# A change to a kernel

A Trainium2 kernel in raw Bass. Each change is traced through the code before it is run; then its result is given, and at the end why.

## The inputs

From the reference program:

~~~python
kernel_name = 'mk_prb_d1_jaxref_r4_6e888b'
~~~

The reference program's inputs, by name, type and shape:

~~~text
L0_attn_x: float32 [8, 1024, 256]
L0_attn_Wq: float32 [256, 256]
L0_attn_bq: float32 [256]
L0_attn_Wk: float32 [256, 256]
L0_attn_bk: float32 [256]
L0_attn_Wv: float32 [256, 256]
L0_attn_bv: float32 [256]
L0_attn_Wo: float32 [256, 256]
L0_attn_bo: float32 [256]
L0_ffn_Wg: float32 [256, 8]
L0_ffn_W1: float32 [8, 256, 352]
L0_ffn_W2: float32 [8, 256, 352]
L0_ffn_W3: float32 [8, 352, 256]
L0_ffn_Ws1: float32 [256, 704]
L0_ffn_Ws2: float32 [256, 704]
L0_ffn_Ws3: float32 [704, 256]
~~~

## The kernel

This version passes the check below. Parts that the changes do not touch are left out, as marked.

~~~python
from contextlib import ExitStack
import numpy as np
import concourse.bass as bass
from concourse import mybir
F32 = mybir.dt.float32
F32R = mybir.dt.float32r
I32 = mybir.dt.int32
U32 = mybir.dt.uint32
ALU = mybir.AluOpType
ACT = mybir.ActivationFunctionType
AX = mybir.AxisListType
P = 128
NB, S, D = 8, 1024, 256
N = NB * S
NH, HD = 16, 16
NE, HE = 8, 352
HC = ((0, 128), (128, 128), (256, 96))
GT = 512
NG = N // GT
NT = N // P
NBLK = (2 * N - NE) // GT + NE
# ... lines 22 to 24 left out
SCALE = float(HD) ** -0.5
EPS = 1e-5
class Program:
    def __init__(self, nc, ctx):
        self.nc, self.ctx = nc, ctx
        self.queues = {e: [] for e in ("tensor", "vector", "scalar", "gpsimd", "sync")}
        self.sems, self.at, self.waited = {}, {}, {}
    def sem(self, name):
        if name not in self.sems:
            self.sems[name] = self.ctx.enter_context(self.nc.semaphore("s_" + name))
            self.at[name] = 0
        return self.sems[name]
    def wait(self, eng, *marks):
        for m in marks:
            if m is None:
                continue
            name, value = m
            if self.waited.get((eng, name), 0) < value:
                self.waited[eng, name] = value
                self.queues[eng].append(lambda e, s=self.sems[name], v=value: e.wait_ge(s, v))
    def put(self, eng, fn, *marks, sig=True):
        self.wait(eng, *marks)
# ... lines 47 to 53 left out
    def dma(self, eng, slot, out, in_, *marks, slow=False):
        self.wait(eng, *marks)
        s = self.sem(slot)
        self.at[slot] += 16
        self.queues[eng].append(
            lambda e: e.dma_start(out, in_, allow_slow_non_contiguous=slow).then_inc(s, 16))
        return slot, self.at[slot]
# ... lines 61 to 68 left out
def build(nc, t, out):
    ctx = ExitStack()
    with ctx:
        pr = Program(nc, ctx)
        put, dma, wait = pr.put, pr.dma, pr.wait
# ... lines 74 to 77 left out
        def sbuf(stack, name, shape, dt=F32):
            return stack.enter_context(nc.sbuf_tensor(name, shape, dt))
        def dram(name, shape):
            return nc.dram_tensor(name, shape, F32).ap()
        ps = ctx.enter_context(nc.psum_tensor("ps", [P, 8, 512], F32))
        Xn = dram("Xn", [N, D])
        QKh = dram("QKh", [2 * D, N])
        QKl = dram("QKl", [2 * D, N])
        Vd = dram("Vd", [N, D])
        Alid = dram("Alid", [2, NH, 2, S])
# ... lines 88 to 91 left out
        def mm(o, l, r, start, stop, *m, sig=False):
            return pe(lambda e: e.matmul(o, l, r, start=start, stop=stop), *m, sig=sig)
        def mm3(o, ks, *m, sig=False, first=True, last=True):
            wait("tensor", *m)
# ... lines 96 to 103 left out
        def transpose(o, in_, *m, sig=False):
            return pe(lambda e: e.transpose(o, in_, ident[:, :]), *m, sig=sig)
        ident = sbuf(ctx, "ident", [P, P])
        WoH, WoL = (sbuf(ctx, n, [P, 2, D], F32R) for n in ("WoH", "WoL"))
        bor = sbuf(ctx, "bor", [P, D])
        Lg = sbuf(ctx, "Lg", [P, NT, NE])
# ... lines 110 to 115 stand in the diff
        mT = sbuf(ctx, "mT", [32, 2, P], F32R)
        xr = sbuf(ctx, "xr", [P, 2, 4, D])
        OPS = sbuf(ctx, "OPS", [P, 12 * S], F32R)
        QO = OPS[:, 0:6 * S].rearrange("p (k h n) -> p k h n", k=3, h=2)
        KO = OPS[:, 6 * S:12 * S].rearrange("p (k h n) -> p k h n", k=3, h=2)
        VB = sbuf(ctx, "VB", [P, 8 * S])
        vb = VB[:, :].rearrange("p (b c n) -> p b c n", b=2, c=8)
        m_ident = dma("sync", "c_ident", ident[:, :], t["c_ident"])
        m_bor = dma("sync", "c_bor", bor[:, :], t["bo"].rearrange("(a n) -> a n", a=1).broadcast_to([P, D]))
        A = ExitStack()
        Wst = sbuf(A, "Wst", [P, 2, 2, D])
# ... lines 127 to 204 stand in the diff
                for j in range(4):
                    tr = transpose(ps[:, banks[c], j * P:(j + 1) * P], src[:, j, c * P:(c + 1) * P],
                                   sig=c == 1 and j == 3)
            b = banks[0]
            a = act(lambda e: e.copy(hi, ps[:, b:b + 2, :]), tr)
            d = dve(lambda e: e.tensor_tensor(lo, ps[:, b:b + 2, :], hi.bitcast(F32), ALU.subtract), a)
            free[banks[0]] = free[banks[1]] = (a, d)
            return tr, (a, d)
        def columns(g):
            k = g % 2
# ... lines 215 to 229 stand in the diff
                                          XH[:, k, c, :], XL[:, k, c, :]) for c in range(2)],
                        *free.get(bank, ()), sig=True)
                a = act(lambda e, o=o, bank=bank: e.activation(qkH[:, k, o, :], ps[:, bank, :], ACT.Identity,
                                                               bias=bqk[:, o:o + 1]), q)
                d = dve(lambda e, o=o, bank=bank: e.scalar_tensor_tensor(
# ... lines 235 to 276 stand in the diff
        wraw = sbuf(B, "wraw", [P, RAW])
        zero = sbuf(B, "zero", [P, D])
        R = B
# ... lines 280 to 286 left out
        tri = sbuf(R, "tri", [P, P])
        onesm = sbuf(R, "onesm", [P, P])
        crow = sbuf(R, "crow", [P, 8 + 16 + NBLK + 1])
        dma("gpsimd", "c_r", tri[:, :], t["c_tri"], *done_a)
        m_cr = dma("gpsimd", "c_r", crow[:, :], t["c_row"])
# ... lines 292 to 302 stand in the diff
            return a.rearrange("p (n u) -> p n u", u=1).broadcast_to([P, NT, NE])
        rev = over_tiles(crow[:, 0:8])
        def tt(o, a, b, op, *m):
# ... lines 306 to 319 left out
        def route():
            wait("vector", *done_a, m_cr)
# ... lines 322 to 388 left out
            m = dve(lambda e, b=b: e.scalar_tensor_tensor(b[:, :, :], over_tiles(cnt["base"][:, :]), float(GT), b[:, :, :],
                                                          ALU.mult, ALU.add), m)
# ... lines 391 to 395 left out
            m = dve(lambda e: e.tensor_copy(slot[:, 0, :], rs["m1"][:, :]), m)
# ... lines 397 to 402 left out
        def scatter_group(g, last=[None, None]):
            k = g % 2
            ld = dma("gpsimd", f"xg{k}", xr[:, k, :, :], xn_v[g], last[k], *done_a)
            wait("gpsimd", ld, routed["slot"], m_zs[0])
            nm = f"sc{k}"
            s = pr.sem(nm)
# ... lines 409 to 425 left out
        m_wraw, m_split, m_wstore = {}, {}, {}
        def load_expert(e):
            w1, w2, w3 = wsource(e)
            wait("gpsimd", *m_split.get(e - 1, ()), m_wz)
# ... lines 430 to 433 left out
        def split_expert(e):
            w = WB[e % 2]
            a = act(lambda q: q.copy(w[:, 0:RAW], wraw[:, :]), m_wraw[e], m_wz, m_wstore.get(e - 2), *done_a)
            b = pool(lambda q: q.tensor_tensor(w[:, RAW:2 * RAW], wraw[:, :], w[:, 0:RAW].bitcast(F32),
                                               ALU.subtract), a)
            m_split[e] = (a, b)
# ... lines 440 to 515 stand in the diff
            b, j = divmod(r, NH // 2)
            wait("tensor", m_exp[r, kc, 0], m_exp[r, kc, 1], m_v[b], *(free[4] if kc == 0 else ()))
            for hh in range(2):
# ... lines 519 to 525 stand in the diff
                m_pv_batch[b] = q
                k2 = r % 2
                a = act(lambda e: e.copy(accs[:, k2, :], ps[:, 4, :]), q, m_acc.get(r - 2), *done_a)
                free[4] = (a,)
                m_pv[r] = a
        m_ot, m_od = {}, {}
        def normalise_heads(r):
            b, j = divmod(r, NH // 2)
            k2 = r % 2
            bank = take()
# ... lines 536 to 592 stand in the diff
                max_rows(r + 1)
            if kc == 0 and r >= 1 and r + 2 < NPAIR:
                load_pair(r + 2)
            if r < NE + 2:
                if kc == 1:
                    load_expert(r)
                if kc == 4:
                    split_expert(r)
                if kc == 7:
# ... lines 602 to 634 stand in the diff
        m_h, m_hfree, m_sg, m_hf = {}, {}, {}, {}
        def gate_up(xh, xl, w, hc, *m):
            h0, hn = HC[hc]
# ... lines 638 to 641 left out
            wait("tensor", *m)
# ... lines 643 to 655 left out
            a2 = act(lambda e: e.copy(HH[0:hn, s, :], hf[0:hn, k, :]), d, m_hfree.get(s))
            d2 = dve(lambda e: e.tensor_tensor(HL[0:hn, s, :], hf[0:hn, k, :], HH[0:hn, s, :].bitcast(F32),
# ... lines 658 to 660 left out
        def down(chunks, extra=()):
            for j in range(4):
                col = slice(j * P, (j + 1) * P)
                ks = []
                for w, hc, n in chunks:
                    hn = HC[hc][1]
                    a = W3_AT + hc * D
                    wait("tensor", *m_h[n])
# ... lines 669 to 675 left out
        m_yr = {}
        xs_v = Xs.rearrange("(b j p) d -> b p j d", p=P, j=4)
        ys_v = Ys.rearrange("(b j p) d -> b p j d", p=P, j=4)
        def gather_weights(b):
            k = b % 3
            wait("gpsimd", m_widx, m_wbfree.get(b - 3), m_wstore[NE + 1], m_wstore[NE], *(done_b if k == 2 else ()))
            nm = f"wb{k}"
            s = pr.sem(nm)
            pr.at[nm] += 16
            pr.queues["gpsimd"].append(lambda e: e.indirect_dma_start(
                WB[k][:, :].bitcast(F32), None, Wd[:, :],
                bass.IndirectOffsetOnAxis(ap=widx[:, b:b + 1], axis=0)).then_inc(s, 16))
            m_wb[b] = (nm, pr.at[nm])
        def load_slots(b):
            m_xr[b] = dma("sync", f"xr{b % 2}", xr[:, b % 2, :, :], xs_v[b], m_xrfree.get(b - 2), *m_scat, m_zs[0])
        def slot_columns(b):
            k = b % 2
            wait("scalar", m_xused.get(b - 2))
            wait("vector", m_xused.get(b - 2))
            m_xrfree[b], m_xcol[b] = to_columns(xr[:, k, :, :], (0, 1), CH[:, k, :, :], CL[:, k, :, :], m_xr[b])
        h_of = {}
        def block_up(b, hc):
            k = b % 2
            h_of[b, hc] = gate_up(CH[:, k, :, :], CL[:, k, :, :], WB[b % 3], hc, *m_xcol[b], m_wb[b])
            m_xused[b] = ("tensor", pr.at["tensor"])
        def block_down(b):
            q = down([(WB[b % 3], hc, h_of[b, hc]) for hc in range(3)])
            m_wbfree[b] = q
            k = b % 2
            a = act(lambda e: e.copy(yr[:, k, :, :].rearrange("p j d -> p (j d)"),
# ... lines 706 to 734 stand in the diff
        base = NBLK
        def load_rows(g):
# ... lines 737 to 746 stand in the diff
        m_ydone = {}
# ... lines 748 to 754 stand in the diff
                pr.at[nm] += 16
                pr.queues["gpsimd"].append(lambda e, c=c, s=s: e.indirect_dma_start(
                    gath[:, j, c, :], None, Ys[:, :],
# ... lines 758 to 764 stand in the diff
            m_xused[base + g] = ("tensor", pr.at["tensor"])
        def shared_down(g):
            q = down([(WB[e], hc, h_of[base + g, e, hc]) for e in range(2) for hc in range(3)],
# ... lines 768 to 770 left out
            wait("vector", q, m_yr.get(base + g - 2), m_prob)
# ... lines 772 to 777 left out
            wait("vector", s1)
# ... lines 779 to 782 left out
            b = pool(lambda e: e.tensor_tensor(xres, xres, bor[:, :].rearrange("p (u d) -> p u d", u=1).broadcast_to(
                [P, 4, D]), ALU.add), m_res[g], m_bor)
# ... lines 785 to 800 stand in the diff
            if g < NG:
                shared_up(g, 0, 1)
# ... lines 803 to 818 left out
        wait("sync", m_out[NG - 1], m_out[NG - 2])
# ... lines 820 to 822 left out
def constants():
    slopes = (1.0 / 2.0 ** (np.arange(NH, dtype=np.float32) / NH)).astype(np.float32)
    k = np.arange(S, dtype=np.float32) - (S - 1)
    alibi = np.stack([slopes[:, None] * k[None, :], slopes[:, None] * -k[None, :]]).astype(np.float32)
    first = (alibi.view(np.uint32) & np.uint32(0xFFFFF000)).view(np.float32)
    alibi = np.stack([first, alibi - first], axis=2)
    tri = np.triu(np.ones((P, P), np.float32), 1)
    row = np.concatenate([8.0 - np.arange(8), 512.0 * np.arange(16), np.arange(NBLK), [0.0]]).astype(np.float32)
    row = np.tile(row[None, :], (P, 1))
    row[:, -1] = np.arange(P)
    return {"c_ident": np.eye(P, dtype=np.float32), "c_alibi": alibi, "c_tri": tri, "c_row": row}
_NAMES = {"L0_attn_x": "x", "L0_attn_Wq": "Wq", "L0_attn_bq": "bq", "L0_attn_Wk": "Wk", "L0_attn_bk": "bk",
          "L0_attn_Wv": "Wv", "L0_attn_bv": "bv", "L0_attn_Wo": "Wo", "L0_attn_bo": "bo", "L0_ffn_Wg": "Wg",
          "L0_ffn_W1": "W1", "L0_ffn_W2": "W2", "L0_ffn_W3": "W3", "L0_ffn_Ws1": "Ws1", "L0_ffn_Ws2": "Ws2",
          "L0_ffn_Ws3": "Ws3"}
def kernel(**inputs):
# ... lines 839 to 851 left out
~~~

## The check

Each version is built for the chip and then run in the instruction-level simulator with its race detector on. The run must end, and the outputs must be finite and agree with the reference within bounds. A version can fail by a data race, a semaphore race, a deadlock, NaN or inf, wrong values, a read of memory that it has not written, or a refusal by the build. The simulator fills memory that was never written with NaN and refuses most reads of bytes that still belong to an earlier tile.

## Change 1, to the kernel above

~~~diff
--- before.py
+++ after.py
@@ -110,6 +110,7 @@
         prob = sbuf(ctx, "prob", [P, 2, NT])
         slot = sbuf(ctx, "slot", [P, 2, NT], I32)
         widx = sbuf(ctx, "widx", [P, NBLK], I32)
+        vst = sbuf(ctx, "vst", [P, 4, D])
         mx = sbuf(ctx, "mx", [P, 2, 2, 8, 2])
         m16 = sbuf(ctx, "m16", [P, 2, 2, 8])
         mneg = sbuf(ctx, "mneg", [P, 2, 2, 2, 8])
@@ -127,78 +128,160 @@
         Wqk = {k: sbuf(A, "W" + k, [P, 2, 2, D], F32R) for k in ("h", "l")}
         Wvst = sbuf(A, "Wvst", [P, 2, D + NE])
         Wv = {k: sbuf(A, "Wv" + k, [P, 2, D + NE], F32R) for k in ("h", "l")}
-        Wost = sbuf(A, "Wost", [P, 2, D])
         bqk = sbuf(A, "bqk", [P, 4])
         bvr = sbuf(A, "bvr", [P, D])
         nhalf = sbuf(A, "nhalf", [P, 4])
-        xt = sbuf(A, "xt", [P, 3, 4, D])
+        xt = sbuf(A, "xt", [P, 4, 4, D])
         stats = sbuf(A, "stats", [P, 2, 4, 6])
         mv = sbuf(A, "mv", [P, 2, 4, 2])
         veps = sbuf(A, "veps", [P, 2, 4])
         rstd = sbuf(A, "rstd", [P, 2, 4])
-        xn = sbuf(A, "xn", [P, 2, 4, D])
+        xn = sbuf(A, "xn", [P, 3, 4, D])
         XH, XL = (sbuf(A, n, [P, 2, 2, GT], F32R) for n in ("XH", "XL"))
         qkH, qkL = (sbuf(A, n, [P, 2, 4, GT], F32R) for n in ("qkH", "qkL"))
-        vs = sbuf(A, "vs", [P, 2, 4, D])
+        vs = sbuf(A, "vs", [P, 2, 4, D + NE])
+        Wost = vs[:, 1, 0:2, 0:D]
         def rows(w):
             return w.rearrange("(c p) n -> p c n", p=P)
         x_v = t["x"].rearrange("b s d -> (b s) d").rearrange("(g j p) d -> g p j d", p=P, j=4)
         m_x, m_norm = {}, {}
         def load_x(g):
-            m_x[g] = dma("sync", f"x{g % 3}", xt[:, g % 3, :, :], x_v[g], m_norm.get(g - 3))
+            m_x[g] = dma("sync", f"x{g % 4}", xt[:, g % 4, :, :], x_v[g], m_norm.get(g - 4))
         load_x(0)
-        load_x(1)
         dma("sync", "c_w", Wst[:, 0, :, :], rows(t["Wq"]))
         dma("sync", "c_w", Wst[:, 1, :, :], rows(t["Wk"]))
         dma("sync", "c_w", Wvst[:, :, 0:D], rows(t["Wv"]))
         dma("sync", "c_w", Wvst[:, :, D:D + NE], rows(t["Wg"]))
-        dma("sync", "c_w", Wost[:, :, :], rows(t["Wo"]))
+        dma("sync", "c_w", Wost, rows(t["Wo"]))
         dma("sync", "c_w", bqk[:, 0:2], t["bq"].rearrange("(m p) -> p m", p=P), slow=True)
         dma("sync", "c_w", bqk[:, 2:4], t["bk"].rearrange("(m p) -> p m", p=P), slow=True)
         m_w = dma("sync", "c_w", bvr[:, :], t["bv"].rearrange("(a n) -> a n", a=1).broadcast_to([P, D]))
+        for g in range(1, 4):
+            load_x(g)
         m_nhalf = pool(lambda e: e.memset(nhalf[:, :], -0.5))
-        m_bq = dve(lambda e: e.tensor_scalar(bqk[:, 0:2], bqk[:, 0:2], SCALE, None, ALU.mult), m_w)
-        a1 = act(lambda e: e.activation(Wqk["h"][:, 0, :, :], Wst[:, 0, :, :], ACT.Copy, scale=SCALE), m_w)
-        a2 = act(lambda e: e.copy(Wqk["h"][:, 1, :, :], Wst[:, 1, :, :]))
-        a3 = act(lambda e: e.copy(Wv["h"][:, :, :], Wvst[:, :, :]))
-        a4 = act(lambda e: e.copy(WoH[:, :, :], Wost[:, :, :]))
-        m_wq = dve(lambda e: e.scalar_tensor_tensor(Wqk["l"][:, 0, :, :], Wst[:, 0, :, :], SCALE,
-                                                    Wqk["h"][:, 0, :, :].bitcast(F32), ALU.mult, ALU.subtract), a1)
-        m_wk = dve(lambda e: e.tensor_tensor(Wqk["l"][:, 1, :, :], Wst[:, 1, :, :],
-                                             Wqk["h"][:, 1, :, :].bitcast(F32), ALU.subtract), a2)
-        m_wv = dve(lambda e: e.tensor_tensor(Wv["l"][:, :, :], Wvst[:, :, :], Wv["h"][:, :, :].bitcast(F32),
-                                             ALU.subtract), a3)
-        m_wo = dve(lambda e: e.tensor_tensor(WoL[:, :, :], Wost[:, :, :], WoH[:, :, :].bitcast(F32),
-                                             ALU.subtract), a4)
-        v0 = pool(lambda e: e.memset(VB[:, :], 0.0))
-        m_vone = pool(lambda e: e.memset(vb.rearrange("p b c (h d) -> p (b c) h d", d=32)[:, :, :, HD:HD + 1], 1.0), v0)
-        k0 = pool(lambda e: e.memset(QO[64:96, :, :, :].bitcast(F32), 1.0), m_vone)
-        k0 = pool(lambda e: e.memset(QO[96:128, :, :, :].bitcast(F32), 0.0), k0)
-        k0 = pool(lambda e: e.memset(KO[64:96, :, :, :].bitcast(F32), 0.0), k0)
-        k0 = pool(lambda e: e.memset(KO[96:128, :, :, :].bitcast(F32), 0.0), k0)
-        k1 = pool(lambda e: e.memset(KO[96:98, :, :, :].bitcast(F32), 1.0), k0)
-        m_opz = dma("gpsimd", "c_one", KO[66:68, :, :, :].bitcast(F32), KO[96:98, :, :, :].bitcast(F32), k1)
         m_alibi = dma("gpsimd", "c_ali", Alid[:, :, :, :], t["c_alibi"])
+        m_pad = [None] * 3
+        def pad(i):
+            m = ("gpsimd", pr.at["gpsimd"])
+            if i == 0:
+                m_pad[0] = pool(lambda e: e.memset(QO[64:96, :, :, :].bitcast(F32), 1.0), m)
+            elif i == 1:
+                pool(lambda e: e.memset(KO[64:96, :, :, :].bitcast(F32), 0.0), m)
+            elif i == 2:
+                m = pool(lambda e: e.memset(KO[96:98, :, :, :].bitcast(F32), 1.0), m)
+                m_pad[1] = dma("sync", "c_one", KO[66:68, :, :, :].bitcast(F32), KO[96:98, :, :, :].bitcast(F32), m)
+            elif i == 3:
+                m_pad[2] = pool(lambda e: e.memset(VB[:, :], 0.0), m)
+            elif i == 4:
+                m_pad[2] = pool(lambda e: e.memset(
+                    vb.rearrange("p b c (h d) -> p (b c) h d", d=32)[:, :, :, HD:HD + 1], 1.0), m_pad[2])
         xn_v = Xn.rearrange("(g j p) d -> g p j d", p=P, j=4)
         v_v = Vd.rearrange("(g j p) n -> g p j n", p=P, j=4)
         m_rstd, m_xnst, m_xev, m_xmm, m_qkst, m_vst, m_tr = {}, {}, {}, {}, {}, {}, {}
         free = {}
-        def layer_stats(g):
+        px = [0]
+        def take():
+            bank = 5 + px[0] % 3
+            px[0] += 1
+            return bank
+        m_wt = {}
+        def split_weights():
+            m_bq = dve(lambda e: e.tensor_scalar(bqk[:, 0:2], bqk[:, 0:2], SCALE, None, ALU.mult), m_w)
+            a1 = act(lambda e: e.activation(Wqk["h"][:, 0, :, :], Wst[:, 0, :, :], ACT.Copy, scale=SCALE), m_w)
+            a2 = act(lambda e: e.copy(Wqk["h"][:, 1, :, :], Wst[:, 1, :, :]))
+            a3 = act(lambda e: e.copy(Wv["h"][:, :, :], Wvst[:, :, :]))
+            a4 = act(lambda e: e.copy(WoH[:, :, :], Wost))
+            m_wq = dve(lambda e: e.scalar_tensor_tensor(Wqk["l"][:, 0, :, :], Wst[:, 0, :, :], SCALE,
+                                                        Wqk["h"][:, 0, :, :].bitcast(F32), ALU.mult, ALU.subtract), a1)
+            m_wk = dve(lambda e: e.tensor_tensor(Wqk["l"][:, 1, :, :], Wst[:, 1, :, :],
+                                                 Wqk["h"][:, 1, :, :].bitcast(F32), ALU.subtract), a2)
+            m_wv = dve(lambda e: e.tensor_tensor(Wv["l"][:, :, :], Wvst[:, :, :], Wv["h"][:, :, :].bitcast(F32),
+                                                 ALU.subtract), a3)
+            m_wo = dve(lambda e: e.tensor_tensor(WoL[:, :, :], Wost, WoH[:, :, :].bitcast(F32),
+                                                 ALU.subtract), a4)
+            m_wt.update(bq=m_bq, qk=(m_wq, m_wk), v=m_wv, o=m_wo)
+        NPAIR = NB * NH // 2
+        m_ops, m_st_last, m_a_last, m_mrow = {}, {}, {}, {}
+        def load_pair(r, part=None):
+            b, j = divmod(r, NH // 2)
+            k = r % 3
+            nm = f"op{k}"
+            at = slice(b * S, (b + 1) * S)
+            if part in (None, 0):
+                wait("sync", m_pad[0], m_pad[1], m_alibi, m_st_last.get(r - 3), m_a_last.get(r - 3), *m_qkst[2 * b], *m_qkst[2 * b + 1])
+            for i in range(4) if part is None else (part,):
+                dst, o, parts, al = ((QO, 0, (QKh, QKl, QKh, QKl), 1), (KO, D, (QKh, QKh, QKl, QKl), 0))[i // 2]
+                for n in (0, 1) if i % 2 == 0 else (2, 3):
+                    dma("sync", nm, dst[16 * n:16 * n + 16, k, :, :].bitcast(F32),
+                        parts[n][o + 32 * j:o + 32 * j + 32, at].rearrange("(h d) n -> d h n", d=HD))
+                if i % 2:
+                    m_ops[r] = dma("sync", nm, dst[64 + 2 * al:66 + 2 * al, k, :, :].bitcast(F32),
+                                   Alid[al, 2 * j:2 * j + 2, :, :].rearrange("h r n -> r h n"))
+        m_mxfree = {}
+        n_unit = [0]
+        def score_max(bank=None):
+            r, u = divmod(n_unit[0], 32)
+            if r == NPAIR:
+                return
+            n_unit[0] += 1
+            hh, i, half = u // 16, (u // 2) % 8, u % 2
+            k = r % 3
+            bank = take() if bank is None else bank
+            q = mm(ps[:, bank, :], QO[0:96, k, hh, i * P:(i + 1) * P], KO[0:96, k, hh, half * GT:(half + 1) * GT],
+                   True, True, m_ops[r], *free.get(bank, ()), sig=True)
+            d = dve(lambda e: e.reduce_max(mx[:, r % 2, hh, i, half:half + 1], ps[:, bank, :], AX.X), q)
+            free[bank] = (d,)
+            if u == 31:
+                m_a_last[r] = q
+                k2 = r % 2
+                m = dve(lambda e: e.tensor_reduce(m16[:, k2, :, :], mx[:, k2, :, :, :], AX.X, ALU.max), d)
+                m1 = act(lambda e: e.activation(mneg[:, k2, :, 0, :].bitcast(F32R), m16[:, k2, :, :], ACT.Copy,
+                                                scale=-1.0), m, m_mxfree.get(r - 2))
+                m_mrow[r] = dve(lambda e: e.scalar_tensor_tensor(mneg[:, k2, :, 1, :], m16[:, k2, :, :], -1.0,
+                                                                 mneg[:, k2, :, 0, :], ALU.mult, ALU.subtract), m1)
+        m_max = {}
+        def max_rows(r, bank=None):
+            k2 = r % 2
+            bank = take() if bank is None else bank
+            q = transpose(ps[0:32, bank, 0:P], mneg[:, k2, :, :, :].rearrange("p h l i -> p (h l i)"),
+                          m_mrow[r], m_ident, *free[bank], sig=True)
+            m_mxfree[r] = q
+            d = act(lambda e: e.copy(mT[:, k2, :], ps[0:32, bank, 0:P]), q, m_max.get(r - 2))
+            free[bank] = (d,)
+            for hh in range(2):
+                m_max[r] = dma("sync", f"mx{k2}", QO[96:98, r % 3, hh, :].bitcast(F32).rearrange("l (i n) -> l i n", n=P),
+                               mT[16 * hh:16 * hh + 16, k2, :].bitcast(F32), d)
+        m_v, m_vst2, m_pv_batch = {}, {}, {}
+        v_rows = Vd.rearrange("(b f c p) n -> b f p c n", p=P, c=4, f=2)
+        def load_v(b, f):
+            i = 2 * b + f
+            ld = dma("gpsimd", "vst", vst[:, :, :], v_rows[b, f], m_vst2.get(i - 1), m_vst[2 * b + f])
+            m_v[b] = m_vst2[i] = pool(lambda e: e.tensor_copy(
+                vb[:, b % 2, 4 * f:4 * f + 4, :].rearrange("p c (h d) -> p c h d", d=32)[:, :, :, 0:HD],
+                vst[:, :, :].rearrange("p c (h d) -> p c h d", d=HD)), ld, m_pad[2], m_pv_batch.get(b - 2))
+        def layer_stats(g, half):
             k = g % 2
-            for j in range(4):
-                s = dve(lambda e, j=j: e.bn_stats(stats[:, k, j, :], xt[:, g % 3, j, :]), m_x[g])
-            for j in range(4):
-                s = dve(lambda e, j=j: e.bn_aggr(mv[:, k, j, :], stats[:, k, j, :]), s if j == 0 else None)
-            s = dve(lambda e: e.tensor_scalar(veps[:, k, :], mv[:, k, :, 1], EPS, None, ALU.add), s)
-            m_rstd[g] = pool(lambda e: e.tensor_tensor(rstd[:, k, :], veps[:, k, :], nhalf[:, :], ALU.pow), s, m_nhalf)
-        def normalise(g):
+            for j in (2 * half, 2 * half + 1):
+                s = dve(lambda e, j=j: e.bn_stats(stats[:, k, j, :], xt[:, g % 4, j, :]), m_x[g])
+            if half:
+                wait("vector", s)
+                for j in range(4):
+                    s = dve(lambda e, j=j: e.bn_aggr(mv[:, k, j, :], stats[:, k, j, :]))
+                s = dve(lambda e: e.tensor_scalar(veps[:, k, :], mv[:, k, :, 1], EPS, None, ALU.add), s)
+                m_rstd[g] = pool(lambda e: e.tensor_tensor(rstd[:, k, :], veps[:, k, :], nhalf[:, :], ALU.pow),
+                                 s, m_nhalf, ("gpsimd", pr.at["gpsimd"]))
+        def normalise(g, half):
             k = g % 2
-            wait("vector", m_rstd[g], m_tr.get(g - 2), m_xnst.get(g - 2))
-            for j in range(4):
-                s = dve(lambda e, j=j: e.tensor_scalar(xn[:, k, j, :], xt[:, g % 3, j, :], mv[:, k, j, 0:1],
+            n = g % 3
+            wait("vector", m_rstd[g], m_tr.get(g - 3), m_xnst.get(g - 3))
+            for j in (2 * half, 2 * half + 1):
+                s = dve(lambda e, j=j: e.tensor_scalar(xn[:, n, j, :], xt[:, g % 4, j, :], mv[:, k, j, 0:1],
                                                        rstd[:, k, j:j + 1], ALU.subtract, ALU.mult))
-            m_norm[g] = s
-            m_xnst[g] = dma("sync", f"xn{k}", xn_v[g], xn[:, k, :, :], s)
+            if half:
+                m_norm[g] = s
+                m_xnst[g] = dma("sync", f"xn{n}", xn_v[g], xn[:, n, :, :], s)
+                if g + 2 >= 4 and g + 2 < NG:
+                    load_x(g + 2)
         def to_columns(src, banks, hi, lo, *m):
             wait("tensor", m_ident, *m, *free.get(banks[0], ()), *free.get(banks[1], ()))
             for c in range(2):
@@ -215,15 +298,15 @@
             b = 2 * k
             wait("scalar", *m_xmm.get(g - 2, ()))
             wait("vector", *m_xmm.get(g - 2, ()))
-            m_tr[g], m_xev[g] = to_columns(xn[:, k, :, :], (b, b + 1), XH[:, k, :, :], XL[:, k, :, :], m_norm[g])
+            m_tr[g], m_xev[g] = to_columns(xn[:, g % 3, :, :], (b, b + 1), XH[:, k, :, :], XL[:, k, :, :], m_norm[g])
         ring_a = [0]
-        def project(g):
+        def project(g, fills):
             k = g % 2
-            wait("tensor", *m_xev[g], m_wq, m_wk, m_wv)
-            wait("scalar", *m_qkst.get(g - 2, ()), m_bq)
-            wait("vector", *m_qkst.get(g - 2, ()), m_vst.get(g - 2), m_w)
+            wait("tensor", *m_xev[g], *m_wt["qk"], m_wt["v"])
+            wait("scalar", *m_qkst.get(g - 2, ()), m_vst.get(g - 2), m_wt["bq"], m_wt["o"])
+            wait("vector", *m_qkst.get(g - 2, ()), m_w)
             for o in range(4):
-                bank = 4 + ring_a[0] % 4
+                bank = 4 + ring_a[0] % 3
                 ring_a[0] += 1
                 w, m0 = o // 2, (o % 2) * P
                 q = mm3(ps[:, bank, :], [(Wqk["h"][:, w, c, m0:m0 + P], Wqk["l"][:, w, c, m0:m0 + P],
@@ -235,42 +318,74 @@
                     qkL[:, k, o, :], ps[:, bank, :], bqk[:, o:o + 1], qkH[:, k, o, :].bitcast(F32),
                     ALU.add, ALU.subtract), a)
                 free[bank] = (a, d)
+                fills[o]()
             at = slice(g * GT, (g + 1) * GT)
             s1 = dma("sync", f"qh{k}", QKh.rearrange("(o p) n -> p o n", p=P)[:, :, at], qkH[:, k, :, :].bitcast(F32), a)
             s2 = dma("sync", f"ql{k}", QKl.rearrange("(o p) n -> p o n", p=P)[:, :, at], qkL[:, k, :, :].bitcast(F32), d)
             m_qkst[g] = (s1, s2)
             for j in range(4):
-                bank = 4 + ring_a[0] % 4
+                bank = 4 + ring_a[0] % 3
                 ring_a[0] += 1
                 q = mm3(ps[:, bank, 0:D + NE], [(XH[:, k, c, j * P:(j + 1) * P], XL[:, k, c, j * P:(j + 1) * P],
                                                  Wv["h"][:, c, :], Wv["l"][:, c, :]) for c in range(2)],
                         *free.get(bank, ()), sig=True)
-                d = dve(lambda e, j=j, bank=bank: e.tensor_tensor(
-                    vs[:, k, j, :], ps[:, bank, 0:D], bvr[:, :], ALU.add), q)
-                d2 = dve(lambda e, j=j, bank=bank: e.tensor_copy(Lg[:, 4 * g + j, :], ps[:, bank, D:D + NE]))
-                free[bank] = (d, d2)
+                a = act(lambda e, j=j, bank=bank: e.copy(vs[:, k, j, :], ps[:, bank, 0:D + NE]), q)
+                free[bank] = (a,)
+                fills[4 + j]()
             m_xmm[g] = (q,)
-            m_vst[g] = dma("sync", f"vs{k}", v_v[g], vs[:, k, :, :], d)
-            return d2
-        layer_stats(0)
-        normalise(0)
+            wait("gpsimd", ("gpsimd", pr.at["gpsimd"]))
+            m = pool(lambda e: e.tensor_copy(Lg[:, 4 * g:4 * g + 4, :], vs[:, k, :, D:D + NE]), a)
+            d = pool(lambda e: e.tensor_tensor(
+                vs[:, k, :, 0:D], vs[:, k, :, 0:D],
+                bvr[:, :].rearrange("p (u d) -> p u d", u=1).broadcast_to([P, 4, D]), ALU.add), m_w)
+            m_vst[g] = dma("sync", f"vs{k}", v_v[g], vs[:, k, :, 0:D], d)
+            return m
+        AHEAD = 44
+        FIRST = NG - AHEAD // 4
+        layer_stats(0, 0)
+        layer_stats(0, 1)
+        layer_stats(1, 0)
+        layer_stats(1, 1)
+        for half in range(2):
+            normalise(0, half)
         columns(0)
+        split_weights()
+        pad(0)
+        layer_stats(2, 0)
+        for half in range(2):
+            normalise(1, half)
+        layer_stats(2, 1)
         for g in range(NG):
+            if g + 3 < NG:
+                layer_stats(g + 3, 0)
+            if g + 2 < NG:
+                normalise(g + 2, 0)
             if g + 1 < NG:
-                layer_stats(g + 1)
-                if g + 2 < NG:
-                    load_x(g + 2)
-                normalise(g + 1)
                 columns(g + 1)
-            m_lg = project(g)
+            fills = [lambda: None] * 8
+            if g + 2 < NG:
+                fills[1] = lambda g=g: normalise(g + 2, 1)
+            if g + 3 < NG:
+                fills[3] = lambda g=g: layer_stats(g + 3, 1)
+            if g >= FIRST:
+                fills[0] = fills[2] = fills[5] = fills[7] = lambda: score_max(7)
+            pad(g + 1)
+            m_lg = project(g, fills)
+            if g in (4, 5):
+                load_v(0, g - 4)
+            if g == FIRST + 8:
+                max_rows(0, 7)
+            if 2 <= g < 6:
+                for i in (0, 1) if g % 2 == 0 else (2, 3):
+                    load_pair(g // 2 - 1, i)
         done_a = [m_lg, *m_qkst[NG - 1], *m_qkst[NG - 2], m_vst[NG - 1], m_vst[NG - 2],
-                  m_xnst[NG - 1], m_xnst[NG - 2], *m_xmm[NG - 1], m_wo, m_w]
+                  m_xnst[NG - 1], m_xnst[NG - 2], m_xnst[NG - 3], *m_xmm[NG - 1], m_wt["o"], m_w]
         A.close()
         B = ExitStack()
+        NPT = 8
+        pta = sbuf(B, "pta", [P, NPT // 2, S])
         WB = [sbuf(B, f"WB{i}", [P, 2 * RAW], F32R) for i in range(2)]
-        NPT = 8
-        pt = sbuf(B, "pt", [P, NPT, S])
-        vst = sbuf(B, "vst", [P, 4, D])
+        ptb = sbuf(B, "ptb", [P, NPT // 2, S])
         accs = sbuf(B, "accs", [P, 2, GT])
         rc = sbuf(B, "rc", [P, 2, 4, 4])
         ot = sbuf(B, "ot", [P, 8, D])
@@ -292,11 +407,6 @@
         m_ones = pool(lambda e: e.memset(onesm[:, :], 1.0), *done_a)
         m_zero = pool(lambda e: e.memset(zero[:, :], 0.0))
         m_wz = pool(lambda e: e.memset(wraw[:, W3_AT + 2 * D:RAW], 0.0))
-        px = [0]
-        def take():
-            bank = 5 + px[0] % 3
-            px[0] += 1
-            return bank
         def over_tiles(a):
             return a.rearrange("p (u e) -> p u e", u=1).broadcast_to([P, NT, NE])
         def over_experts(a):
@@ -440,76 +550,26 @@
         def store_expert(e):
             m_wstore[e] = dma("gpsimd", f"wst{e % 2}", Wd[e * P:(e + 1) * P, :], WB[e % 2][:, :].bitcast(F32),
                               *m_split[e])
-        NPAIR = NB * NH // 2
-        m_ops, m_st_last, m_a_last, m_mrow = {}, {}, {}, {}
-        def load_pair(r):
-            b, j = divmod(r, NH // 2)
-            k = r % 3
-            wait("sync", m_opz, m_alibi, m_st_last.get(r - 3), m_a_last.get(r - 3), *m_qkst[2 * b], *m_qkst[2 * b + 1])
-            nm = f"op{k}"
-            at = slice(b * S, (b + 1) * S)
-            for dst, o, parts, al in ((QO, 0, (QKh, QKl, QKh, QKl), 1), (KO, D, (QKh, QKh, QKl, QKl), 0)):
-                for i, src in enumerate(parts):
-                    r0 = o + 32 * j
-                    dma("sync", nm, dst[16 * i:16 * i + 16, k, :, :].bitcast(F32),
-                        src[r0:r0 + 32, at].rearrange("(h d) n -> d h n", d=HD))
-                last = dma("sync", nm, dst[64 + 2 * al:66 + 2 * al, k, :, :].bitcast(F32),
-                           Alid[al, 2 * j:2 * j + 2, :, :].rearrange("h r n -> r h n"))
-            m_ops[r] = last
-        m_v, m_vst2, m_pv_batch = {}, {}, {}
-        v_rows = Vd.rearrange("(b f c p) n -> b f p c n", p=P, c=4, f=2)
-        def load_v(b, f):
-            i = 2 * b + f
-            ld = dma("gpsimd", "vst", vst[:, :, :], v_rows[b, f], m_vst2.get(i - 1), *done_a)
-            m_v[b] = m_vst2[i] = pool(lambda e: e.tensor_copy(
-                vb[:, b % 2, 4 * f:4 * f + 4, :].rearrange("p c (h d) -> p c h d", d=32)[:, :, :, 0:HD],
-                vst[:, :, :].rearrange("p c (h d) -> p c h d", d=HD)), ld, m_vone, m_pv_batch.get(b - 2))
-        m_mxfree = {}
-        def score_max(r, u):
-            hh, i, half = u // 16, (u // 2) % 8, u % 2
-            k = r % 3
-            bank = take()
-            q = mm(ps[:, bank, :], QO[0:96, k, hh, i * P:(i + 1) * P], KO[0:96, k, hh, half * GT:(half + 1) * GT],
-                   True, True, m_ops[r], *free[bank], sig=True)
-            d = dve(lambda e: e.reduce_max(mx[:, r % 2, hh, i, half:half + 1], ps[:, bank, :], AX.X), q)
-            free[bank] = (d,)
-            if u == 31:
-                m_a_last[r] = q
-                k2 = r % 2
-                m = dve(lambda e: e.tensor_reduce(m16[:, k2, :, :], mx[:, k2, :, :, :], AX.X, ALU.max), d)
-                m1 = dve(lambda e: e.tensor_scalar(mneg[:, k2, :, 0, :].bitcast(F32R), m16[:, k2, :, :], -1.0, None,
-                                                   ALU.mult), m, m_mxfree.get(r - 2))
-                m_mrow[r] = dve(lambda e: e.scalar_tensor_tensor(mneg[:, k2, :, 1, :], m16[:, k2, :, :], -1.0,
-                                                                 mneg[:, k2, :, 0, :], ALU.mult, ALU.subtract), m1)
-        m_max = {}
-        def max_rows(r):
-            k2 = r % 2
-            bank = take()
-            q = transpose(ps[0:32, bank, 0:P], mneg[:, k2, :, :, :].rearrange("p h l i -> p (h l i)"),
-                          m_mrow[r], m_ident, *free[bank], sig=True)
-            m_mxfree[r] = q
-            d = dve(lambda e: e.tensor_copy(mT[:, k2, :], ps[0:32, bank, 0:P]), q, m_max.get(r - 2))
-            free[bank] = (d,)
-            for hh in range(2):
-                m_max[r] = dma("sync", f"mx{k2}", QO[96:98, r % 3, hh, :].bitcast(F32).rearrange("l (i n) -> l i n", n=P),
-                               mT[16 * hh:16 * hh + 16, k2, :].bitcast(F32), d)
+        def pt(s):
+            return pta[:, s, :] if s < NPT // 2 else ptb[:, s - NPT // 2, :]
         m_exp, m_pv, m_pfree, m_acc = {}, {}, {}, {}
         n_exp = [0]
         p_of = {}
-        def scores_exp(r, kc, hh):
+        def scores(r, kc, hh, half):
             k = r % 3
             n = n_exp[0]
+            b0_ = 2 * (n % 2)
+            q = mm(ps[:, b0_ + half, :], KO[0:98, k, hh, kc * P:(kc + 1) * P], QO[0:98, k, hh, half * GT:(half + 1) * GT],
+                   True, True, m_ops[r], m_max[r], *free[b0_ + half], sig=half == 1)
+            if half == 0:
+                return
             n_exp[0] += 1
-            b0_ = 2 * (n % 2)
-            wait("tensor", m_ops[r], m_max[r], *free[b0_], *free[b0_ + 1])
-            for half in range(2):
-                q = mm(ps[:, b0_ + half, :], KO[:, k, hh, kc * P:(kc + 1) * P], QO[:, k, hh, half * GT:(half + 1) * GT],
-                       True, True, sig=half == 1)
             if kc == 7 and hh == 1:
                 m_st_last[r] = q
             s = n % NPT
             p_of[r, kc, hh] = s
-            a = act(lambda e: e.activation(pt[:, s, :], ps[:, b0_:b0_ + 2, :], ACT.Exp), q, m_pfree.get(s), *done_a)
+            a = act(lambda e: e.activation(pt(s), ps[:, b0_:b0_ + 2, :], ACT.Exp), q, m_pfree.get(s),
+                    *(done_a if s >= NPT // 2 else ()))
             free[b0_] = free[b0_ + 1] = (a,)
             m_exp[r, kc, hh] = a
         def values(r, kc):
@@ -519,7 +579,7 @@
                 for half in range(2):
                     g4 = 2 * hh + half
                     q = mm(ps[32 * g4:32 * g4 + 32, 4, :], vb[:, b % 2, kc, 32 * (2 * j + hh):32 * (2 * j + hh) + 32],
-                           pt[:, p_of[r, kc, hh], half * GT:(half + 1) * GT], kc == 0, kc == 7, sig=g4 == 3)
+                           pt(p_of[r, kc, hh])[:, half * GT:(half + 1) * GT], kc == 0, kc == 7, sig=g4 == 3)
             for hh in range(2):
                 m_pfree[p_of[r, kc, hh]] = q
             if kc == 7:
@@ -536,57 +596,36 @@
             wait("tensor", m_pv[r], *free[bank])
             for c in range(4):
                 q = transpose(ps[:, bank, c * P:(c + 1) * P], accs[:, k2, c * P:(c + 1) * P], sig=c == 3)
-            m_acc[r] = q
-            v = ps[:, bank, :].rearrange("p (c g d) -> p c g d", c=4, g=4)
-            m = dve(lambda e: e.reciprocal(rc[:, k2, :, :], v[:, :, :, HD]), q)
-            wait("vector", m, m_od.get(b - 1))
+            a = act(lambda e: e.copy(accs[:, k2, :], ps[:, bank, :]), q)
+            free[bank] = (a,)
+            v = accs[:, k2, :].rearrange("p (c g d) -> p c g d", c=4, g=4)
+            m = dve(lambda e: e.reciprocal(rc[:, k2, :, :], v[:, :, :, HD]), a)
+            wait("gpsimd", m, m_od.get(b - 1))
             for hh in range(2):
                 h = 2 * j + hh
                 o = ot[:, :, HD * h:HD * h + HD].rearrange("p (f c) d -> p c f d", f=2)
-                m = dve(lambda e, hh=hh, o=o: e.tensor_tensor(
+                m = pool(lambda e, hh=hh, o=o: e.tensor_tensor(
                     o, v[:, :, 2 * hh:2 * hh + 2, 0:HD],
                     rc[:, k2, :, 2 * hh:2 * hh + 2].rearrange("p c (g u) -> p c g u", u=1).broadcast_to([P, 4, 2, HD]),
                     ALU.mult))
-            free[bank] = (m,)
+            m_acc[r] = m
             if j == NH // 2 - 1:
                 m_od[b] = dma("sync", "od", Od.rearrange("(b c p) d -> b p c d", p=P, c=8)[b],
                               ot[:, :, :], m)
-        load_pair(0)
-        load_pair(1)
-        load_v(0, 0)
-        load_v(0, 1)
+        load_pair(2)
         routing = route()
-        AHEAD = 12
-        step_of_a = [0]
-        def max_step():
-            s = step_of_a[0]
-            step_of_a[0] += 1
-            if s >= 8 * NPAIR:
-                return [lambda: None] * 4
-            r, w = divmod(s, 8)
-            return [lambda u=4 * w + i: score_max(r, u) for i in range(4)]
-        for s in range(AHEAD):
-            if s == 8:
-                load_pair(2)
-            if s == 9:
-                max_rows(0)
-            for f in max_step():
-                f()
         LAG = 2
-        todo = []
-        for s in range(8 * NPAIR + LAG + 1):
+        def b_step(s):
             r, kc = divmod(s, 8)
-            units = max_step()
-            if r < NPAIR:
-                scores_exp(r, kc, 0)
-            units[0]()
-            if r < NPAIR:
-                scores_exp(r, kc, 1)
-            units[1]()
-            units[2]()
-            if LAG <= s < 8 * NPAIR + LAG:
+            for hh in range(2):
+                if r < NPAIR:
+                    scores(r, kc, hh, 0)
+                    scores(r, kc, hh, 1)
+                score_max()
+            score_max()
+            if s >= LAG:
                 values(*divmod(s - LAG, 8))
-            units[3]()
+            score_max()
             if s >= LAG + 8 and (s - LAG) % 8 == 0:
                 normalise_heads((s - LAG) // 8 - 1)
             if kc == 5 and r + 1 < NPAIR:
@@ -602,33 +641,32 @@
                     store_expert(r)
             if 4 * r + kc < NBLK and kc < 4:
                 clear_slots(4 * r + kc)
-            if kc == 3 and 11 <= r < 11 + NG:
-                scatter_group(r - 11)
+            if kc == 3 and 34 <= r < 34 + NG:
+                scatter_group(r - 34)
             if kc == 5 and r % 8 in (2, 3) and r < NPAIR - 8:
                 load_v(r // 8 + 1, r % 8 - 2)
-            next(routing, None)
+            if s % 4 == 3:
+                next(routing, None)
+        for s in range(8 * NPAIR - 8):
+            b_step(s)
         for _ in routing:
             pass
-        done_b = [m_od[NB - 1], m_pv[NPAIR - 1], m_acc[NPAIR - 1], m_st_last[NPAIR - 1], m_a_last[NPAIR - 1],
-                  *free[5], *free[6], *free[7], *free[0], *free[2], m_v[NB - 1]]
         m_slot, m_widx, m_prob = routed["slot"], routed["widx"], routed["prob"]
         B.close()
         C = ExitStack()
+        OH, OL = (sbuf(C, n, [P, 2, GT], F32R) for n in ("OH", "OL"))
+        gath = sbuf(C, "gath", [P, 4, 2, D])
         WB_ = [sbuf(C, f"WB{i}c", [P, 2 * RAW], F32R) for i in range(2)]
         WB = WB + [sbuf(C, "WB2", [P, 2 * RAW], F32R)]
-        OH, OL = (sbuf(C, n, [P, 2, GT], F32R) for n in ("OH", "OL"))
-        gath = sbuf(C, "gath", [P, 4, 2, D])
-        CH = OPS[:, 0:2048].rearrange("p (b c n) -> p b c n", b=2, c=2)
-        CL = OPS[:, 2048:4096].rearrange("p (b c n) -> p b c n", b=2, c=2)
-        HH = OPS[:, 4096:8192].rearrange("p (s n) -> p s n", s=8)
-        HL = OPS[:, 8192:12288].rearrange("p (s n) -> p s n", s=8)
+        CH = OPS[:, 8192:10240].rearrange("p (b c n) -> p b c n", b=2, c=2)
+        CL = OPS[:, 10240:12288].rearrange("p (b c n) -> p b c n", b=2, c=2)
+        HH = OPS[:, 0:4096].rearrange("p (s n) -> p s n", s=8)
+        HL = OPS[:, 4096:8192].rearrange("p (s n) -> p s n", s=8)
         orow = VB[:, 0:1024].rearrange("p (j d) -> p j d", j=4)
         sg = VB[:, 1024:2048].rearrange("p (b n) -> p b n", b=2)
         hf = VB[:, 2048:3072].rearrange("p (b n) -> p b n", b=2)
         yr = VB[:, 3072:5120].rearrange("p (b j d) -> p b j d", b=2, j=4)
         xres = VB[:, 5120:6144].rearrange("p (j d) -> p j d", j=4)
-        for e_ in ("scalar", "vector", "tensor"):
-            wait(e_, *done_b)
         gu = [0]
         nh = [0]
         m_wb, m_wbfree, m_xr, m_xcol, m_xused, m_xrfree = {}, {}, {}, {}, {}, {}
@@ -706,29 +744,10 @@
                                      ps[:, 6:8, :].rearrange("p a n -> p (a n)")), q, m_yr.get(b - 2))
             free[6] = free[7] = (a,)
             m_yr[b] = dma("sync", f"yr{k}", ys_v[b], yr[:, k, :, :], a)
-        gather_weights(0)
-        gather_weights(1)
-        load_slots(0)
-        load_slots(1)
-        slot_columns(0)
-        for b in range(NBLK + 1):
-            if b < NBLK:
-                block_up(b, 0)
-            if b >= 1:
-                block_down(b - 1)
-            if b < NBLK:
-                block_up(b, 1)
-                if b + 1 < NBLK:
-                    slot_columns(b + 1)
-                block_up(b, 2)
-            if b + 2 < NBLK:
-                gather_weights(b + 2)
-                load_slots(b + 2)
-        done_c = [m_yr[NBLK - 1], m_yr[NBLK - 2]]
         ms = {}
-        for i in range(2):
+        def load_shared(i):
             ms[i] = dma("sync", f"ws{i}", WB[i][:, :].bitcast(F32), Wd[(NE + i) * P:(NE + i + 1) * P, :],
-                        m_wbfree[NBLK - 3 + i])
+                        m_wbfree[NBLK - 3 + i], m_wstore[NE + 1], m_wstore[NE])
         od_v = Od.rearrange("(g j p) d -> g p j d", p=P, j=4)
         out_v = out.rearrange("b s d -> (b s) d").rearrange("(g j p) d -> g p j d", p=P, j=4)
         m_xr2, m_or, m_orfree, m_oc, m_gf, m_g, m_res, m_resf = {}, {}, {}, {}, {}, {}, {}, {}
@@ -737,10 +756,13 @@
             k = (base + g) % 2
             m_xr[base + g] = dma("sync", f"xr{k}", xr[:, k, :, :], xn_v[g], m_xrfree.get(base + g - 2))
         def load_o(g):
-            m_or[g] = dma("sync", "or", orow, od_v[g], m_orfree.get(g - 1))
+            m_or[g] = dma("sync", "or", orow, od_v[g], m_orfree.get(g - 1) if g else m_pv[NPAIR - 1], m_od[NB - 1])
         def o_columns(g):
             wait("scalar", m_xused.get(base + g - 1))
             wait("vector", m_xused.get(base + g - 1), )
+            if g == 0:
+                wait("scalar", *done_b)
+                wait("vector", *done_b)
             wait("scalar", m_ydone.get(g - 1))
             wait("vector", m_ydone.get(g - 1))
             m_orfree[g], m_oc[g] = to_columns(orow, (0, 1), OH[:, :, :], OL[:, :, :], m_or[g])
@@ -748,7 +770,7 @@
         m_out = {}
         def gather_rows(g, j):
             i = 4 * g + j
-            wait("gpsimd", *done_c, m_gf.get(i - 4), m_prob)
+            wait("gpsimd", m_yr[NBLK - 1], m_yr[NBLK - 2], m_gf.get(i - 4), m_prob)
             nm = f"ga{j}"
             for c in range(2):
                 s = pr.sem(nm)
@@ -758,7 +780,7 @@
                     bass.IndirectOffsetOnAxis(ap=slot[:, c, i:i + 1], axis=0)).then_inc(s, 16))
             m_g[i] = (nm, pr.at[nm])
         def load_res(g):
-            m_res[g] = dma("sync", "res", xres, x_v[g], m_resf.get(g - 1))
+            m_res[g] = dma("sync", "res", xres, x_v[g], m_resf.get(g - 1) if g else m_pv[NPAIR - 1])
         def shared_up(g, e, hc):
             k = (base + g) % 2
             h_of[base + g, e, hc] = gate_up(CH[:, k, :, :], CL[:, k, :, :], WB[e], hc, *m_xcol[base + g], ms[e])
@@ -785,16 +807,44 @@
             a = pool(lambda e: e.tensor_tensor(yr[:, k, :, :], yr[:, k, :, :], xres, ALU.add), m_gf[4 * g + 3], b)
             m_resf[g] = a
             m_yr[base + g] = m_out[g] = dma("sync", f"yr{k}", out_v[g], yr[:, k, :, :], a)
-        m_yr[base - 2], m_yr[base - 1] = m_yr[NBLK - 2], m_yr[NBLK - 1]
-        load_rows(0)
-        load_rows(1)
-        load_o(0)
-        load_res(0)
+        gather_weights(0)
+        gather_weights(1)
+        load_slots(0)
+        load_slots(1)
+        for s in range(8 * NPAIR - 8, 8 * NPAIR):
+            b_step(s)
+        slot_columns(0)
+        for s in range(8 * NPAIR, 8 * NPAIR + LAG):
+            b_step(s)
+        block_up(0, 0)
+        normalise_heads(NPAIR - 1)
+        done_b = [m_od[NB - 1], m_pv[NPAIR - 1], m_acc[NPAIR - 1], m_v[NB - 1]]
+        for b in range(NBLK + 1):
+            if 0 < b < NBLK:
+                block_up(b, 0)
+            if b == NBLK:
+                shared_up(0, 0, 0)
+            if b >= 1:
+                block_down(b - 1)
+            if b < NBLK:
+                block_up(b, 1)
+                slot_columns(b + 1)
+                block_up(b, 2)
+            if b + 2 < NBLK:
+                gather_weights(b + 2)
+                load_slots(b + 2)
+            if b == NBLK - 2:
+                load_shared(0)
+                load_rows(0)
+            if b == NBLK - 1:
+                load_shared(1)
+                load_rows(1)
+                load_o(0)
+                load_res(0)
         for j in range(4):
             gather_rows(0, j)
-        slot_columns(base)
         for g in range(NG + 1):
-            if g < NG:
+            if 0 < g < NG:
                 shared_up(g, 0, 0)
             if g >= 1:
                 shared_down(g - 1)
~~~

### Trace

1. The diff in order.
   - `vst` moves to `ctx`.
   - `xt` goes 3→4 slots, `xn` 2→3, `vs` gains NE columns, and `Wost` becomes a view of `vs[:, 1]`.
   - The pad memsets are split into `pad(i)`; K/Q rows 98 to 127 are no longer set.
   - `load_pair`, `score_max`, `max_rows`, `load_v` move ahead and run inside phase A. Bank 7 goes to `score_max`, the project ring uses banks 4 to 6.
   - Stats and normalise are cut in halves. The V evacuation goes to ACT, then Pool.
   - `pt` splits into `pta`/`ptb`, and `pta` drops `done_a`.
   - `normalise_heads` evacuates by ACT and multiplies on Pool.
   - Routing steps every fourth step; scatters start at r=34.
   - Phase C is reordered: `OH/OL/gath` first, `CH/CL/HH/HL` swapped, the global `done_b` wait removed, block and shared phases overlapped.

2. Space in phase A.
   - `ctx`: 512+4096+1024+2048+512+512+156+4096+256+128+256+1024+8192+49152+32768 = 104732.
   - A: 4096+8192+2112+4224+16+1024+16+16384+192+64+32+32+12288+16384+32768+8448 = 106272.
   - The sum is 211004 against 208 KiB = 212992 usable, the Trainium skill's SBUF page figure. About 1.9 KiB is spare, enough for small alignment padding. B drops `vst` as `ctx` gains it.

3. `Wost` inside `vs[:, 1, 0:2, 0:D]`. Does `project(1)` overwrite it early? The writer is ACT `e.copy(vs[:, k, j, :], ...)`, and `wait("scalar", ..., m_wt["o"])` holds it behind `m_wo`, the last reader. `a4` is earlier on ACT and `m_wo` waited for it. Closed.

4. Stats pipeline.
   - Before the loop: stats 0, 1; normalise 0; stats(2,0) into `stats[0]` after its bn_aggr; normalise 1; stats(2,1).
   - Trip g=0: stats(3,0), normalise(2,0), columns(1) with `m_norm[1]` known, then fills normalise(2,1), which calls load_x(4) waiting `m_norm[0]`, then stats(3,1), which overwrites `mv[1]` only after its `wait("vector", s)` on a bn_stats issued behind normalise(1).
   - g=13: normalise(15,1), no load. g=14: columns(15).
   - `veps` is rewritten only after DVE waited the earlier `m_rstd`.
   - `xn` slot g%3 waits `m_tr` and `m_xnst` of g-3, and `done_a` lists three stores. Consistent.

5. Pool path. `m` waits the last ACT copy, `d` follows on the same queue, and `m_vst` waits `d`, whose count includes `m`. A reuse of `vs` waits `m_vst.get(g-2)` on scalar. `m_lg` is the last Lg copy. Pool touches no PSUM here.

6. Pads. `pad(0)` runs first, `pad(1)` at g=0, `pad(2)` at g=1, VB zero at g=2, ones at g=3. `load_pair(0,0)` at g=2 waits `m_pad[0]` and `m_pad[1]`, both set by then. `load_v(0,0)` at g=4 has `m_pad[2]` with the ones. Do matmuls read unset rows 98 up? Max scores use `[0:96]`, scores `[0:98]`; KO 96:98 is ones, QO 96:98 comes from `max_rows`. Every row is written.

7. Early score counts.
   - FIRST = 16 - 11 = 5, four units each for g=5..15, total 44. Pair 0 (32 units) ends at g=12, and `max_rows(0, 7)` is at g=13.
   - Pair 0 loads at g=2,3; pair 1 at g=4,5, first needed at g=13.
   - In B, after step 8r+5, 32r+68 units are issued, while `max_rows(r + 1)` needs 32r+64. `load_pair(r + 2)` at 8r precedes unit 32r+64, which is not yet issued at 32r+48.
   - Bank 7 is outside 4 to 6, and each reuse waits `free`.

8. `pta` without `done_a`. It takes 16384 bytes at A's base: `Wst` 0-4096, `Wqk` to 12288, `Wvst` to 14400, and most of `Wv["h"]` (to 16512). The readers are ACT and DVE splits, awaited by tensor in `project`, and the projection matmuls. The first exp waits a later matmul `q`, and the Trainium skill says matmuls complete in program order. Closed. `ptb`, WB and `accs` keep `done_a`; `rc` at s=10 follows vector's `done_a` wait from the first `next(routing)` at s=3.

9. Head normalisation. ACT overwrites `accs[k2]` after the four transposes (`q`). DVE waits `a`, Pool waits DVE's mark. `m_acc[r]` is the last Pool multiply, and the copy of r+2 waits it, which also orders the reuse of `rc` through ACT, tensor and ACT. `ot` waits `m_od.get(b - 1)`. Operands are SBUF with three free dims.

10. Routing pace. `next(routing)` runs at s%4==3, so 68 calls precede step 275, where `scatter_group(0)` needs `routed["slot"]`; earlier 91 calls preceded step 91. The number of yields lies in left-out lines, so nothing printed contradicts it. The generator is drained before `B.close()`.

11. Phase C aliases.
    - `OH/OL/gath` = 16384, exactly `pta`; WB copies land on WB; `WB2` lies on `ptb` plus 1024 bytes of `accs`.
    - `gather_weights(2)` waits `done_b`, assigned before the b loop; k=0 and 1 do not evaluate it.
    - `CH`/`CL` are KO slots 1 and 2. `slot_columns(0)` comes after step 511, and its ACT write waits a transpose issued after every score matmul. `HH`/`HL` are written after `block_up(0, 0)`, later still.
    - VB: `sg`, `hf`, `yr` come after matmuls issued behind the last `values`; `xres` and `orow` wait `m_pv[NPAIR - 1]`. `o_columns(0)` waits `done_b`.

12. PSUM with tensor's `done_b` wait gone. `to_columns` waits `free[0]`, `free[1]`. `block_down` sets `free[6] = free[7]`; the waits inside `gate_up` and `down` are in left-out lines. Banks reused block after block need some guard there, and `free` carries the old marks; no printed line shows a gap.

13. The tail: `load_shared(0)` at b=37 uses `m_wbfree[36]` (WB 0), (1) at b=38 uses `m_wbfree[37]`. `load_rows(0)` at b=37 precedes `slot_columns(39)` at b=38. `shared_up(0,0,0)` at b=39 finds `m_xcol[39]` and `ms[0]`. `gather_rows` comes after `block_down(38)` set `m_yr[38]`. In the g loop `0 < g` skips the repeat. Sync waits of `load_slots` on scatters (r ≤ 49) block nothing the last steps need, so no cycle forms.

14. No fault was found. The riskiest new access is the exp into `pta` without `done_a`, closed by the wait on `q` behind the in-order projections. Doubt remains over unseen yields and `gate_up` banks. The forecast is a pass.

Verdict before the run: it passes the check (chance of passing: 77 in 100).

### Result

The version passed the check.

## Why change 1 passed

A near version was refused by the build:

~~~text
AssertionError: ran out of SBUF while allocating tensor vs (dt.float32[128, 2, 4, 264]); need 8448B, have 8192B (base=221152, top=229344)
  line 888, in kernel: build(nc, t, out)
  line 143, in build: vs = sbuf(A, "vs", [P, 2, 4, D + NE])
  line 79, in sbuf: return stack.enter_context(nc.sbuf_tensor(name, shape, dt))
~~~

From that version to this one (the hunks that bear on the fault; 13 others are left out):

~~~diff
--- before.py
+++ after.py
@@ -129,5 +129,4 @@
         Wvst = sbuf(A, "Wvst", [P, 2, D + NE])
         Wv = {k: sbuf(A, "Wv" + k, [P, 2, D + NE], F32R) for k in ("h", "l")}
-        Wost = sbuf(A, "Wost", [P, 2, D])
         bqk = sbuf(A, "bqk", [P, 4])
         bvr = sbuf(A, "bvr", [P, D])
@@ -142,4 +141,5 @@
         qkH, qkL = (sbuf(A, n, [P, 2, 4, GT], F32R) for n in ("qkH", "qkL"))
         vs = sbuf(A, "vs", [P, 2, 4, D + NE])
+        Wost = vs[:, 1, 0:2, 0:D]
         def rows(w):
             return w.rearrange("(c p) n -> p c n", p=P)
@@ -153,5 +153,5 @@
         dma("sync", "c_w", Wvst[:, :, 0:D], rows(t["Wv"]))
         dma("sync", "c_w", Wvst[:, :, D:D + NE], rows(t["Wg"]))
-        dma("sync", "c_w", Wost[:, :, :], rows(t["Wo"]))
+        dma("sync", "c_w", Wost, rows(t["Wo"]))
         dma("sync", "c_w", bqk[:, 0:2], t["bq"].rearrange("(m p) -> p m", p=P), slow=True)
         dma("sync", "c_w", bqk[:, 2:4], t["bk"].rearrange("(m p) -> p m", p=P), slow=True)
@@ -190,5 +191,5 @@
             a2 = act(lambda e: e.copy(Wqk["h"][:, 1, :, :], Wst[:, 1, :, :]))
             a3 = act(lambda e: e.copy(Wv["h"][:, :, :], Wvst[:, :, :]))
-            a4 = act(lambda e: e.copy(WoH[:, :, :], Wost[:, :, :]))
+            a4 = act(lambda e: e.copy(WoH[:, :, :], Wost))
             m_wq = dve(lambda e: e.scalar_tensor_tensor(Wqk["l"][:, 0, :, :], Wst[:, 0, :, :], SCALE,
                                                         Wqk["h"][:, 0, :, :].bitcast(F32), ALU.mult, ALU.subtract), a1)
@@ -197,5 +198,5 @@
             m_wv = dve(lambda e: e.tensor_tensor(Wv["l"][:, :, :], Wvst[:, :, :], Wv["h"][:, :, :].bitcast(F32),
                                                  ALU.subtract), a3)
-            m_wo = dve(lambda e: e.tensor_tensor(WoL[:, :, :], Wost[:, :, :], WoH[:, :, :].bitcast(F32),
+            m_wo = dve(lambda e: e.tensor_tensor(WoL[:, :, :], Wost, WoH[:, :, :].bitcast(F32),
                                                  ALU.subtract), a4)
             m_wt.update(bq=m_bq, qk=(m_wq, m_wk), v=m_wv, o=m_wo)
@@ -303,5 +304,5 @@
             k = g % 2
             wait("tensor", *m_xev[g], *m_wt["qk"], m_wt["v"])
-            wait("scalar", *m_qkst.get(g - 2, ()), m_vst.get(g - 2), m_wt["bq"])
+            wait("scalar", *m_qkst.get(g - 2, ()), m_vst.get(g - 2), m_wt["bq"], m_wt["o"])
             wait("vector", *m_qkst.get(g - 2, ()), m_w)
             for o in range(4):
~~~

Phase A's SBUF was nearly full. The near version held a separate `Wost = sbuf(A, "Wost", [P, 2, D])`, 2 × 256 × 4 = 2048 bytes per partition. Its build stopped at `vs`: 8448 bytes needed, 8192 left between base 221152 and top 229344, so 256 short.

The passing version deletes that tensor and writes `Wost = vs[:, 1, 0:2, 0:D]`. By the message's figures the base falls to 219104, `vs` ends at 227552, and 1792 bytes remain. The rule that decides is the allocator's limit, taken from the message.

The alias brings a hazard of its own: ACT later writes `vs[:, k, j, :]` over the raw weights. The changed line `wait("scalar", *m_qkst.get(g - 2, ()), m_vst.get(g - 2), m_wt["bq"], m_wt["o"])` holds those copies behind `m_wo`, the last reader of `Wost`. The other reader, `a4`, is covered too, since `m_wo` waits for it. The alias without `m_wt["o"]` was not run; the near version stopped in the build and shows only the lack of space.

On a chip. No chip run of this version is shown, and a pass in the simulator leaves that open.

The trace in hindsight. The forecast was right. Step 2 decided it, the byte sum; step 3 checked that the alias is guarded.

Step 2 is false in one number: "About 1.9 KiB is spare". Its tensor sum of 211004 recounts correctly, but the message's base and top leave 1792 bytes, 1.75 KiB; 196 bytes more were unavailable than it assumed.

Step 11 misplaces one write: `HH` and `HL` are first written inside `block_up(0, 0)`, by the `gate_up` that it calls, not after it. That call is still issued after step 511, so the order it argues for stands.

Step 14 names the exp into `pta` as riskiest; the near run points to the space instead.

Step 10 rested on the unseen yields of `route`, step 12 on the unseen bank waits in `gate_up` and `down`, and step 11's size of `WB2` on the unseen `RAW`. The pass settles the first doubt, and the second for the simulator only.

To carry over. When a change enlarges buffers in a nearly full phase and makes a staging tensor a view of a later buffer, add the phase up in bytes with a margin for allocator overhead. Then check that the buffer's first writer waits for the view's last reader.
